# A change to a kernel

A Trainium2 kernel in raw Bass. Each change is traced through the code before it is run; then its result is given, and at the end why.

## The inputs

From the reference program:

~~~python
kernel_name = 'mk_macaron_d2_jaxref_r8_a1fea6'
~~~

The reference program's inputs, by name, type and shape:

~~~text
L0_attn_x: float32 [2, 1024, 128]
L0_attn_Wq: float32 [128, 128]
L0_attn_bq: float32 [128]
L0_attn_Wk: float32 [128, 128]
L0_attn_bk: float32 [128]
L0_attn_Wv: float32 [128, 1024]
L0_attn_bv: float32 [1024]
L0_attn_gamma: float32 [128]
L0_attn_beta: float32 [128]
L0_ffn_W_r: float32 [128, 128]
L0_ffn_W_k: float32 [128, 128]
L0_ffn_W_v: float32 [128, 128]
L0_ffn_mu_r: float32 [128]
L0_ffn_mu_k: float32 [128]
L1_attn_Wq: float32 [128, 128]
L1_attn_Wk: float32 [128, 128]
L1_attn_Wv: float32 [128, 128]
L1_attn_Wbeta: float32 [8, 128]
L1_attn_bbeta: float32 [8]
L1_attn_Walpha: float32 [8, 128]
L1_attn_balpha: float32 [8]
L1_attn_Wo: float32 [128, 128]
L1_attn_bo: float32 [128]
L1_ffn_Wr: float32 [128, 16]
L1_ffn_br: float32 [16]
L1_ffn_W1: float32 [16, 128, 128]
L1_ffn_b1: float32 [16, 128]
L1_ffn_g1: float32 [16, 128]
L1_ffn_be1: float32 [16, 128]
L1_ffn_W2: float32 [16, 128, 128]
L1_ffn_b2: float32 [16, 128]
~~~

## The kernel

This version passes the check below. Parts that the changes do not touch are left out, as marked.

~~~python
from contextlib import ExitStack
import concourse.bass as bass
from concourse import mybir
F32 = mybir.dt.float32
BF16 = mybir.dt.bfloat16
I32 = mybir.dt.int32
ACT = mybir.ActivationFunctionType
ALU = mybir.AluOpType
AX = mybir.AxisListType
P = 128
B, S = 2, 1024
NT = B * S // P
TB = NT // B
NH, DK = 8, 16
# ... lines 15 to 40 left out
def build(nc, A):
    with ExitStack() as ctx:
# ... lines 43 to 185 left out
        def norm_vector_stats(dve, vs, n, half, double, apply=True):
# ... lines 187 to 221 left out
        def norm_tensor(pe, n, half, groups=(0, 1)):
# ... lines 223 to 250 left out
        def norm_scalar_xt(act, n, half, permuted=False, affine=False):
# ... lines 252 to 258 left out
        def norm_vector_xt(dve, n, half, permuted=False, affine=False):
# ... lines 260 to 304 left out
        def ffn_tensor_r(pe, f, half):
            for q in (2 * half, 2 * half + 1):
                pe.wait_ge(f.mixed, f.mix0 + 4 * half + 3 + q % 2)
                if f.same("r", q, "k", q):
                    pe.wait_ge(f.relu, f.before + q + 1)
                elif half and f.same("r", q, "r", q - 2):
                    pe.wait_ge(f.rs, f.before + q - 1)
                for j in range(4):
                    at = 512 * (q % 2) + j * P
                    ins = pe.matmul(f.bank("r", q)[:, j * P:(j + 1) * P], f.xr[half][:, at:at + P], wc("ffn_r"),
                                    start=True, stop=True)
                ins.then_inc(f.r, 1)
        def ffn_tensor_v(pe, f, half):
            for q in (2 * half, 2 * half + 1):
                pe.wait_ge(f.ka, f.before + q + 1)
                if f.same("v", q, "r", q):
                    pe.wait_ge(f.rs, f.before + q + 1)
                elif half and f.same("v", q, "v", q - 2):
                    pe.wait_ge(f.done, f.before + q - 1)
                for j in range(4):
                    ins = pe.matmul(f.bank("v", q)[:, j * P:(j + 1) * P], f.ka_[q][:, j * P:(j + 1) * P], wc("ffn_v"),
                                    start=True, stop=True)
                ins.then_inc(f.v, 1)
        def ffn_scalar_k(act, f, half):
            for q in (2 * half, 2 * half + 1):
                act.wait_ge(f.k, f.before + q + 1)
                nc.scalar.activation(f.relu_[q], f.bank("k", q), ACT.Relu).then_inc(f.relu, 1)
                act.wait_ge(f.relu, f.before + q + 1)
                nc.scalar.activation(f.ka_[q], f.relu_[q], ACT.Square).then_inc(f.ka, 1)
        def ffn_scalar_r(act, f, half):
            for q in (2 * half, 2 * half + 1):
                act.wait_ge(f.r, f.before + q + 1)
                nc.scalar.activation(f.gate_[q], f.bank("r", q), ACT.Tanh, scale=0.5).then_inc(f.rs, 1)
        def ffn_vector_add(dve, vs, f, half):
            for q in (2 * half, 2 * half + 1):
                dve.wait_ge(f.rs, f.before + q + 1)
                dve.wait_ge(f.v, f.before + q + 1)
                nc.vector.scalar_tensor_tensor(out=f.t_[q], in0=f.gate_[q], scalar=1.0, in1=f.bank("v", q), op0=ALU.add,
                                               op1=ALU.mult).then_inc(f.done, 1)
                dve.wait_ge(f.done, f.before + q + 1)
                xq = x[:, 4 * q:4 * q + 4, :]
                nc.vector.scalar_tensor_tensor(
                    out=xq, in0=f.t_[q].rearrange("p (a b) -> p a b", a=4), scalar=0.25, in1=xq,
                    op0=ALU.mult, op1=ALU.add).then_inc(f.added, 1)
                dve.wait_ge(f.added, f.before + q + 1)
        NQ = 4
        a_qs = arena_b(0, B, NH, S)
        a_ks = arena_b(8192, B, NH, S)
        a_v = arena_f(16384, NT, NH, 32)
        a_p = arena_f(20480, 16, 512)
        a_parts = arena_b(20480, B, 6, S)
        a_f = [arena_f(26624 + 2048 * i, S) for i in range(2)]
        a_r = [arena_f(27648 + 2048 * i, S) for i in range(2)]
        a_sel = route_f(384, 2 * P).bitcast(BF16)[:, 0:4 * 64].rearrange("p (h c) -> p h c", h=4)
        a_ot = arena_f(28672, S)
        a_tmp = arena_f(29696, 2, 4, P // 2)
        a_nm = arena_f(30720, 2, 2, 16)
        a_nmr = arena_f(30784, NQ, 4)
        a_nmj = arena_f(30800, NQ, 4)
        a_nmb = arena_b(30816, 2, 48)
        a_nmt = arena_b(30864, 2, P)
        a_rd = arena_f(30992, 4, 4)
        class a:
            raw, f32 = sem("a_qk_product"), sem("a_qk_float")
            p1, r1, p2, p3 = sem("a_part1"), sem("a_rest1"), sem("a_part2"), sem("a_part3")
            vps, v = sem("a_values_product"), sem("a_values")
            stored = [sem(f"a_parts_stored{i}") for i in range(2 * B)]
            stack = [sem(f"a_stack{i}") for i in range(4)]
            onesv = sem("a_ones_set")
            mp, mpu = sem("a_ring_filled"), sem("a_ring_taken")
            sp, sel = sem("a_rows_selected"), sem("a_rows_in")
            mn, nm = sem("a_negmax"), sem("a_negmax_parts")
            nmrow = [sem(f"a_negmax_rows{i}") for i in range(2)]
            st, ex, av = sem("a_scores"), sem("a_probs"), sem("a_values_summed")
            ot_a, ot_v = sem("a_out_by_scalar"), sem("a_out_by_vector")
            otp, done = sem("a_out_turned"), sem("a_out_normalised")
        HEADS = [(b, h) for b in range(B) for h in range(NH)]
        NO = 2 * len(HEADS) // NQ
        def octet(o):
            b, h0 = HEADS[NQ * (o // 2)]
# ... lines 385 to 391 stand in the diff
                ring.append(("mp", o, k))
                if k == TURN_AFTER and o:
                    ring.append(("turn", o - 1, 0))
        ring.append(("turn", NO - 1, 0))
        turn_at = {o: i for i, (kind, o, k) in enumerate(ring) if kind == "turn"}
        last_mp = {o: i for i, (kind, o, k) in enumerate(ring) if kind == "mp" and k == 31}
        RING_FIRST = turn_at[0] + 4
        RING_OVER = 212
        NSC = 32 * NO
        FREE_FROM = 216
        def ring_upto(n):
            return min(len(ring), RING_FIRST + (n * (len(ring) - RING_FIRST) + RING_OVER - 1) // RING_OVER)
        def score_bank(n):
            return n % 3 if n < FREE_FROM else (n - FREE_FROM) % 4
        def att_tensor_project(pe, n, half):
            pe.wait_ge(n.xt_a, n.turned[half] + 1)
            pe.wait_ge(n.xt_v, n.turned[half] + 1)
            for i in range(2):
                att_tensor_qk(pe, half, i)
            att_tensor_v(pe, half)
        V_BANKS = (6, 4)
        def att_tensor_qk(pe, half, i, groups=(0, 1)):
            if half:
                pe.wait_ge(n1.xt_a, n1.turned[1] + 1)
                pe.wait_ge(n1.xt_v, n1.turned[1] + 1)
                pe.wait_ge(a.f32, 2 + i)
            for g in groups:
                ins = pe.matmul(ps[:, (0 if half else 2 * i) + g, :], wc(("att_q", "att_k")[i]),
                                xt[:, half, PAD + 512 * g:PAD + 512 * (g + 1)], start=True, stop=True)
            if 1 in groups:
                ins.then_inc(a.raw, 1)
        def att_tensor_v(pe, half, ts=tuple(range(TB))):
            pe.wait_ge(s_wvs, 2)
            if half:
                pe.wait_ge(a.sel, NSEL)
            for t in ts:
                ins = pe.matmul(ps[:, V_BANKS[half] + t // 4, (t % 4) * P:(t % 4 + 1) * P],
                                xt[:, half, PAD + t * P:PAD + (t + 1) * P], wvs[:, :], start=True, stop=True)
            if TB - 1 in ts:
                ins.then_inc(a.vps, 1)
        Q_PARTS, K_PARTS = (0, 0, 1, 2, 0, 1), (1, 2, 0, 0, 0, 1)
        NSEL = 3 * NQ
        SELECT_BANKS = (2, 4)
        def select_of(i):
            h, what = i // 3, i % 3
            if what == 0:
                return h, 0, Q_PARTS, 0, a_qs[0:96, 0, h, 0:512]
            return h, 3, K_PARTS, 512 * (what - 1), a_ks[0:96, 0, h, 512 * (what - 1):512 * what]
        def att_tensor_select(pe, i):
            h, first, parts, at, _ = select_of(i)
            if i == 0:
                pe.wait_ge(s_set, 9)
            if i < 2:
                pe.wait_ge(a.f32, 2)
                pe.wait_ge(a.p3, i + 1)
            else:
                pe.wait_ge(a.sel, i - 1)
            for c in range(3):
                one, two = parts[2 * c], parts[2 * c + 1]
                out = ps[32 * c:32 * c + 32, SELECT_BANKS[i % 2], :]
                if one == two:
                    ins = pe.matmul(out, a_sel[:, h, 16:48], a_parts[:, 0, first + one, at:at + 512], start=True, stop=True)
                else:
                    pe.matmul(out, a_sel[:, h, 32:64], a_parts[:, 0, first + one, at:at + 512], start=True, stop=False)
                    ins = pe.matmul(out, a_sel[:, h, 0:32], a_parts[:, 0, first + two, at:at + 512], start=False, stop=True)
            ins.then_inc(a.sp, 1)
        def att_scalar_select(act, i):
            act.wait_ge(a.sp, i + 1)
            nc.scalar.activation(select_of(i)[4], ps[0:96, SELECT_BANKS[i % 2], :], ACT.Copy).then_inc(a.sel, 1)
        def att_scalar_f32(act, half, i):
            u = 2 * half + i
            act.wait_ge(a.raw, u + 1)
            if half:
                act.wait_ge(a.r1, u - 1)
            bank = 0 if half else 2 * i
            nc.scalar.activation(a_f[i].rearrange("p (a b) -> p a b", a=2), ps[:, bank:bank + 2, :],
                                 ACT.Identity, bias=wc("bq" if i == 0 else "bk")).then_inc(a.f32, 1)
            act.wait_ge(a.f32, u + 1)
            nc.scalar.activation(a_parts[:, half, 3 * i, :], a_f[i], ACT.Copy).then_inc(a.p1, 1)
        def att_scalar_part2(act, half, i):
            u = 2 * half + i
            act.wait_ge(a.r1, u + 1)
            nc.scalar.activation(a_parts[:, half, 3 * i + 1, :], a_r[i], ACT.Copy).then_inc(a.p2, 1)
        def att_vector_rest(dve, half, i):
            u = 2 * half + i
            dve.wait_ge(a.p1, u + 1)
            if half:
                dve.wait_ge(a.p3, u - 1)
            nc.vector.tensor_tensor(a_r[i], a_f[i], a_parts[:, half, 3 * i, :], ALU.subtract).then_inc(a.r1, 1)
        def att_vector_part3(dve, half, i):
            u = 2 * half + i
            dve.wait_ge(a.r1, u + 1)
            dve.wait_ge(a.p2, u + 1)
            nc.vector.tensor_tensor(a_parts[:, half, 3 * i + 2, :], a_r[i], a_parts[:, half, 3 * i + 1, :],
                                    ALU.subtract).then_inc(a.p3, 1)
        def att_vector_values(dve, half):
            dve.wait_ge(a.vps, half + 1)
            nc.vector.tensor_tensor(
                a_v[:, TB * half:TB * (half + 1), :, 0:DK],
                ps[:, V_BANKS[half]:V_BANKS[half] + 2, :].rearrange("p a (b c d) -> p (a b) c d", b=4, c=NH),
                bc(bvs[:, :].rearrange("p (c d) -> p c d", c=NH).unsqueeze(1), [P, TB, NH, DK]),
                ALU.add).then_inc(a.v, 1)
        def att_sync_store(sp, b, i):
            for k, made in enumerate((a.p1, a.p2, a.p3)):
                sp.wait_ge(made, 2 * b + i + 1)
                sp.dma_start(scratch[b, i, :, k], a_parts[:, b, 3 * i + k, :]).then_inc(a.stored[2 * b + i], 16)
        def att_sync_back(sp, b, i, quad, first=0):
            hs = slice(NQ * quad, NQ * quad + NQ)
            sp.wait_ge(a.stored[2 * b + i], 48)
            dst, runs = ((a_qs, ((0, 1), (0, 1), (1, 2), (0, 2))), (a_ks, ((1, 2), (0, 1), (0, 1), (0, 2))))[i]
            at = 0
            for part, n in runs:
                sp.dma_start(dst[at:at + DK * n, b, hs, first:],
                             scratch[b, i, hs, part:part + n].rearrange("h k d s -> (k d) h s")[:, :, first:])\
                    .then_inc(a.stack[2 * b + quad], 16)
                at += DK * n
        def att_sync_negmax_rows(sp, first, last):
# ... lines 509 to 517 stand in the diff
            def ring_units(upto):
                while done.ring < upto:
                    u = done.ring
                    ahead(pe, u)
                    kind, o, k = ring[u]
                    b, h0, half = octet(o)
                    bank = RING_BANKS[u % 3]
                    if kind == "mp":
                        if o == 0 and k % 8 == 0:
                            pe.wait_ge(a.sel, 3 * (k // 8 + 1))
                        if o == 0 and k == 1:
                            pe.wait_ge(a.v, 1)
                        if k == 0 and o in STACKED:
                            pe.wait_ge(a.stack[o // 2], 16 * STACKED[o])
                        if u >= 3:
                            pe.wait_ge(a.mpu, u - 2)
                        h, j, keys = h0 + k // 8, 4 * half + k % 8 // 2, k % 2
                        pe.matmul(ps[:, bank, :], a_qs[0:96, b, h, j * P:(j + 1) * P],
                                  a_ks[0:96, b, h, keys * 512:(keys + 1) * 512], start=True, stop=True).then_inc(a.mp, 1)
                    else:
                        pe.wait_ge(a.nm, o + 1)
                        pe.wait_ge(a.mpu, u - 2)
                        pe.transpose(ps[0:48, bank, 0:64].bitcast(BF16), a_nmb[:, o % 2, :], identb[:, :])\
                            .then_inc(a.mp, 1)
                    done.ring += 1
            def scores(n):
# ... lines 544 to 550 stand in the diff
                    pe.wait_ge(a.ex, n - 2 if n < FREE_FROM + 3 else n - 3)
                pe.matmul(ps[:, score_bank(n), :], a_ks[0:99, b, h0 + h4, i * P:(i + 1) * P],
                          a_qs[0:99, b, h0 + h4, half * 512:(half + 1) * 512], start=True, stop=True).then_inc(a.st, 1)
            def values(step):
                o, i = step // 8, step % 8
                b, h0, half = octet(o)
                if i == 0 and o >= 2:
                    pe.wait_ge(a.done, o - 1)
                pe.wait_ge(a.ex, 4 * step + 4)
                for h4 in range(4):
                    ins = pe.matmul(ps[32 * h4:32 * h4 + 32, 4 + half, :], a_v[:, TB * b + i, h0 + h4, :],
                                    a_p[:, (4 * step + h4) % 16, :], start=(i == 0), stop=(i == 7))
                ins.then_inc(a.av, 1)
            def turn_out(o):
                pe.wait_ge(a.ot_v if o % 2 else a.ot_a, o // 2 + 1)
                at = 512 * (o % 2)
                for j in range(4):
                    ins = pe.transpose(ps[:, 4 + o % 2, j * P:(j + 1) * P], a_ot[:, at + j * P:at + (j + 1) * P], cc("ident"))
                ins.then_inc(a.otp, 1)
            ring_units(RING_FIRST)
            pe.wait_ge(a.v, 2)
            pe.wait_ge(l.centred, 2)
            for step in range(NSC // 4):
                o, i = step // 8, step % 8
                for h4 in range(4):
                    scores(4 * step + h4)
                    ring_units(ring_upto(4 * step + h4 + 1))
                    if h4 == 1 and i == 2 and o:
                        turn_out(o - 1)
                    if h4 == 2 and step:
                        values(step - 1)
                between(pe, step)
            values(NSC // 4 - 1)
            summed(pe)
            turn_out(NO - 1)
        def att_vector(dve, vs, between, in_last_octet, copied):
            class done:
                ring = 0
            def keys_joined(o):
                if o:
                    dve.wait_ge(a.nm, o)
                nc.vector.tensor_tensor(a_nmj[:, :, :].rearrange("p h j -> p (h j)"), a_nm[:, 0, o % 2, :], a_nm[:, 1, o % 2, :],
                                        ALU.min).then_inc(a.mn, 1)
            def ring_units(upto):
                while done.ring < upto:
                    u = done.ring
                    kind, o, k = ring[u]
# ... lines 598 to 604 stand in the diff
                                                negate=True).then_inc(a.mpu, 1)
                        if o == NO - 1 and k == 31:
                            dve.wait_ge(a.mpu, u + 1)
# ... lines 608 to 614 stand in the diff
                    between(dve, u)
            def out_copy(o):
                if o % 2:
                    dve.wait_ge(a.av, 8 * (o + 1))
                    if o >= 2:
                        dve.wait_ge(a.otp, o - 1)
                    nc.vector.tensor_copy(a_ot[:, 512:1024], ps[:, 5, :]).then_inc(a.ot_v, 1)
            def out_add(o):
                dve.wait_ge(a.otp, o + 1)
                b, h0, half = octet(o)
                v = ps[:, 4 + half, :].rearrange("p (j h e) -> p j h e", j=4, h=NQ)
                vs.step(nc.vector.reciprocal(a_rd[:, :, :], v[:, :, :, DK]))
                nc.vector.tensor_tensor(
                    a_tmp[:, half, :, :].rearrange("p h (j g) -> p j h g", j=4), v[:, :, :, 0:DK],
                    bc(a_rd[:, :, :].unsqueeze(3), [P, 4, NQ, DK]), ALU.mult).then_inc(a.done, 1)
                dve.wait_ge(a.done, o + 1)
                xq = x[:, TB * b + h0:TB * b + h0 + NQ, 64 * half:64 * (half + 1)]
                vs.step(nc.vector.tensor_tensor(xq, xq, a_tmp[:, half, :, :], ALU.add))
            ring_units(RING_FIRST)
            for o in range(NO):
                if o:
                    ring_units(ring_upto(32 * o + 4))
                    out_copy(o - 1)
                    ring_units(ring_upto(32 * o + 12))
                    if o < NO - 1:
                        out_add(o - 1)
                ring_units(ring_upto(32 * (o + 1)))
            in_last_octet(dve, vs, lambda: out_add(NO - 2))
            out_copy(NO - 1)
            copied()
            out_add(NO - 1)
        def att_scalar(act, between):
            for i in range(2 * B):
                act.wait_ge(a.stored[i], 48)
            for n in range(NSC):
                o, step = n // 32, n // 4
                between(act, n)
                if n % 64 == 38:
                    act.wait_ge(a.av, 8 * o)
                    if o >= 3:
                        act.wait_ge(a.otp, o - 2)
                    nc.scalar.activation(a_ot[:, 0:512], ps[:, 4, :], ACT.Copy).then_inc(a.ot_a, 1)
                if step >= 4:
                    act.wait_ge(a.av, step - 3)
                act.wait_ge(a.st, n + 1)
                nc.scalar.activation(a_p[:, n % 16, :], ps[:, score_bank(n), :], ACT.Exp, scale=0.25).then_inc(a.ex, 1)
            between(act, NSC)
        def att_pool_negmax(pool, gs, octets):
            for o in octets:
                pool.wait_ge(a.mn, o + 1)
# ... lines 665 to 671 stand in the diff
                nc.gpsimd.tensor_tensor(parts[:, 2, :], r1, parts[:, 1, :], ALU.subtract).then_inc(a.nm, 1)
                pool.wait_ge(a.nm, o + 1)
        def att_pool_set(pool):
            nc.gpsimd.memset(a_v[:, :, :, DK:32], 0.0).then_inc(a.onesv, 1)
            pool.wait_ge(a.onesv, 1)
            nc.gpsimd.memset(a_v[:, :, :, DK:DK + 1], 1.0).then_inc(a.onesv, 1)
        def att_sync_ones(sp, b):
            sp.dma_start(a_ks[96:99, b, :, :].rearrange("p h s -> p (h s)").rearrange("p (a c) -> p a c", c=P),
                         bc(onesb[0:3, :].unsqueeze(1), [3, NH * S // P, P])).then_inc(a.stack[2 * b], 16)
        NTL = 2 * S // P + NE - 1
        NGR = (NTL + 3) // 4
        LEAD = 3
        r_lg = route_f(0, TB, NE)
        r_t = route_f(128, TB, NE)
        r_hit = route_f(0, 2, TB, NE)
        r_oh = [route_f(256, 2, TB, NE), route_f(512, 2, TB, NE)]
        r_l2 = route_f(768, TB, NE)
        r_run = route_f(896, 8 + P)
        r_n = route_f(1032, NE).bitcast(I32)
        r_pad = route_f(1048, NE).bitcast(I32)
        r_base = route_f(1064, 1 + NE)
        r_off = route_f(1084, NE)
        r_u = route_f(1100, P)
        r_cnt = route_f(1228, 32)
        r_hot = route_f(1260, 2, 32)
        r_ohb = route_f(1324, 64).bitcast(BF16)
        r_e = [route_f(1388 + 32 * b, 4, TB) for b in range(B)]
        r_slot = [route_f(1452 + 16 * b, 2 * TB).bitcast(I32) for b in range(B)]
        r_tab = [route_f(1484 + 32 * b, 32).bitcast(I32) for b in range(B)]
        r_sel = [route_f(1548 + 64 * b, 2, 32) for b in range(B)]
        r_slotf = route_f(1676, 2 * TB)
        r_end = arena_f(19520, 32, NE)
        r_bias = arena_b(20032, 2, 3, P)
        r_tix = [route_f(1692 + b, 1).bitcast(I32) for b in range(B)]
        r_te = route_f(1694, NE)
        r_tc = route_f(1710, 1)
        t_xg = arena_f(0, B, NGR, 4, P)
        t_y = arena_f(8192, 4, 4, P)
        t_yg = arena_f(10240, B, 2, TB, P)
        t_xt = arena_f(14336, 2, 512)
        t_z = arena_f(15360, 4, 4, P)
        t_a = arena_f(17408, 2, 512)
        t_sq = arena_f(18432, 2, 4, P)
        t_ss = arena_f(19456, 2, 8)
        t_rs = arena_f(19472, 2, 8)
        TURN_IN_BANKS = (0, 1)
        HIDDEN_BANKS = (2, 3, 4, 5)
        TURN_BANK, OUT_BANK = 6, 7
        FILL_BANK = 2
        class Moe:
            logits, gap, gate = sem("e_logits"), sem("e_logit_gap"), sem("e_gate")
            hot, count = sem("e_one_hot"), sem("e_counts")
            base, slot, tab = sem("e_bases"), sem("e_slots"), sem("e_tile_table")
            turned, pick = sem("e_bases_turned"), sem("e_tile_one_hot")
            tix = sem("e_tile_experts")
            got, rows_got = [sem(f"e_bias_rows{b}") for b in range(B)], [sem(f"e_bias_rows_in{b}") for b in range(B)]
            gs, gsel = sem("e_scales_summed"), sem("e_scales_in")
            rows_sent = [sem(f"e_rows_sent{b}") for b in range(B)]
            added = sem("e_x_added")
            def __init__(self, i, b, n, banks):
                self.i, self.b, self.n = i, b, n
                self.logit_bank, self.count_bank = banks
                self.sent, self.bias, self.brow = self.rows_sent[b], self.got[b], self.rows_got[b]
                self.turn = i // B + 1
                self.all_sent = 16 * 2 * TB * (i // B + 1)
        class t:
            xg = [sem(f"t_rows_loaded{g}") for g in range(NGR)]
            xt, xtc = sem("t_rows_turned"), sem("t_rows_in")
            h, sq, sqr = sem("t_hidden"), sem("t_squared"), sem("t_squares_summed")
            z, zt, ac = sem("t_normed"), sem("t_normed_turned"), sem("t_gelu")
            y, yc = sem("t_out"), sem("t_out_copied")
            ys = [sem(f"t_out_stored{k}") for k in range(4)]
            yg = [sem(f"t_out_gathered{k}") for k in range(4)]
        def tiles_in(g):
            return min(4, NTL - 4 * (g % NGR))
        def moe_tensor_logits(pe, m, groups=(0, 1)):
            b = m.b
            for g in groups:
                pe.wait_ge(Raw.xt, 2 * m.i + 1 + g)
                for k in range(4 * g, 4 * g + 4):
# ... lines 752 to 1570 left out
        def _(sp):
# ... lines 1572 to 1607 left out
            for i, parts in enumerate((b1p, b2p)):
                sp.dma_start(bias_parts[:, i], parts[:, :, :]).then_inc(s_b1row, 16)
# ... lines 1610 to 1619 left out
        def out_bias_parts(steps):
            bo, rest = rc("bo")[0:96], route_f(0, P)[0:96]
            parts = [arena_b(31360 + P // 2 * i, P)[0:96] for i in range(3)]
            steps.step(nc.gpsimd.tensor_copy(parts[0], bo))
            steps.step(nc.gpsimd.tensor_tensor(rest, bo, parts[0], ALU.subtract))
            steps.step(nc.gpsimd.tensor_copy(parts[1], rest))
            steps.step(nc.gpsimd.tensor_tensor(parts[2], rest, parts[1], ALU.subtract))
            steps.step(nc.gpsimd.memset(bo3[:, :], 0.0))
            steps.step(nc.gpsimd.tensor_copy(bo3[0:1], parts[0][0:1]))
            steps.step(nc.gpsimd.tensor_copy(bo3[32:33], parts[1][32:33]))
            nc.gpsimd.tensor_copy(bo3[64:65], parts[2][64:65]).then_inc(s_set, 1)
# ... lines 1631 to 1959 left out
    half = DK // 2
# ... lines 1961 to 1999 left out
~~~

## The check

Each version is built for the chip and then run in the instruction-level simulator with its race detector on. The run must end, and the outputs must be finite and agree with the reference within bounds. A version can fail by a data race, a semaphore race, a deadlock, NaN or inf, wrong values, a read of memory that it has not written, or a refusal by the build. The simulator fills memory that was never written with NaN and refuses most reads of bytes that still belong to an earlier tile.

## Change 1, to the kernel above

~~~diff
--- before.py
+++ after.py
@@ -385,7 +385,7 @@
             return b, h0, o % 2
         STACKED = {1: 4 + 1, 2: 8, 4: 8 + 1, 6: 8}
         RING_BANKS = (3, 6, 7)
-        TURN_AFTER = 5
+        TURN_AFTER = 4
         ring = []
         for o in range(NO):
             for k in range(32):
@@ -509,9 +509,10 @@
             for o in range(first, last):
                 b, h0, half = octet(o)
                 sp.wait_ge(a.mpu, turn_at[o] + 1)
-                for k in range(NQ):
-                    sp.dma_start(a_qs[96:99, b, h0 + k, 512 * half:512 * (half + 1)].rearrange("i (j s) -> i j s", j=4),
-                                 a_nmt[12 * k:12 * k + 12, o % 2, :]).then_inc(a.nmrow[o % 2], 16)
+                for i in range(3):
+                    sp.dma_start(a_qs[96 + i:97 + i, b, h0:h0 + NQ, 512 * half:512 * (half + 1)]
+                                 .rearrange("i h (j s) -> (i h) j s", j=4),
+                                 a_nmt[16 * i:16 * i + 16, o % 2, :]).then_inc(a.nmrow[o % 2], 16)
         def att_tensor(pe, between, ahead, summed):
             class done:
                 ring = 0
@@ -544,7 +545,7 @@
                 o, i, h4 = n // 32, n % 32 // 4, n % 4
                 b, h0, half = octet(o)
                 if n % 32 == 0:
-                    pe.wait_ge(a.nmrow[o % 2], 16 * NQ * (o // 2 + 1))
+                    pe.wait_ge(a.nmrow[o % 2], 48 * (o // 2 + 1))
                 if n == FREE_FROM + 3:
                     pe.wait_ge(a.mpu, len(ring))
                 elif n >= 3:
@@ -598,7 +599,7 @@
                     bank = RING_BANKS[u % 3]
                     if kind == "mp":
                         dve.wait_ge(a.mp, u + 1)
-                        if k == 2 and o:
+                        if k == 0 and o:
                             dve.wait_ge(a.mpu, last_mp[o - 1] + 1)
                             keys_joined(o - 1)
                         nc.vector.tensor_reduce(a_nm[:, k % 2, o % 2, k // 2:k // 2 + 1], ps[:, bank, :], AX.X, ALU.max,
@@ -608,7 +609,7 @@
                             keys_joined(o)
                     else:
                         if o >= 2:
-                            dve.wait_ge(a.nmrow[o % 2], 16 * NQ * (o // 2))
+                            dve.wait_ge(a.nmrow[o % 2], 48 * (o // 2))
                         dve.wait_ge(a.mp, u + 1)
                         nc.vector.tensor_copy(a_nmt[0:48, o % 2, :], ps[0:48, bank, 0:64].bitcast(BF16)).then_inc(a.mpu, 1)
                     done.ring += 1
@@ -665,7 +666,7 @@
                 if o >= 2:
                     pool.wait_ge(a.mp, turn_at[o - 2] + 1)
                 nm, r1 = a_nmj[:, :, :], a_nmr[:, :, :]
-                parts = a_nmb[:, o % 2, :].rearrange("p (h i j) -> p i h j", h=NQ, i=3)
+                parts = a_nmb[:, o % 2, :].rearrange("p (i h j) -> p i h j", h=NQ, i=3)
                 gs.step(nc.gpsimd.tensor_copy(parts[:, 0, :], nm))
                 gs.step(nc.gpsimd.tensor_tensor(r1, nm, parts[:, 0, :], ALU.subtract))
                 gs.step(nc.gpsimd.tensor_copy(parts[:, 1, :], r1))
~~~

### Trace

1. Hunks in order.
 - `TURN_AFTER` 5 to 4: moves ring positions `turn_at`, `RING_FIRST` and `ring_upto`.
 - `att_sync_negmax_rows`: four copies of 12 partitions become three copies of 16, from `a_nmt` to rows 96..98 of `a_qs`, on `a.nmrow`.
 - `scores`: the wait becomes `48 * (o // 2 + 1)`.
 - `att_vector` `ring_units`: the join moves from `k == 2` to `k == 0` (`a_nm`, `a_nmj`, `a.mn`).
 - Turn branch: the wait becomes `48 * (o // 2)`.
 - `att_pool_negmax`: columns of `a_nmb` go from (h i j) to (i h j).

2. Ring positions. `NO = 2 * 16 // 4 = 8`, so there are 256 products and 8 turns, 264 units. Octet 0 is units 0..31. Octet 1 starts at 32, and turn(0) now follows k=4 at unit 37 (was 38). Octet 2 starts at 65 with turn(1) at 70. Octet 7 starts at 230 with turn(6) at 235, and turn(7) is 263. `RING_FIRST` = 41.

3. Do scores outrun the turns on the tensor queue? scores(0) follows 41 units, which include unit 37. `ring_upto(32)` = 41 + ceil(7136/212) = 75, past 70. `ring_upto(160)` = 41 + 169 = 210, past turn(5) at 202. `ring_upto(192)` = 41 + 202 = 243, past 235. `ring_upto(212)` = 264, so turn(7) is issued before scores(224), and `pe.wait_ge(a.mpu, len(ring))` at n=219 asks for 264 increments that all have issued producers. Every octet's turn precedes its first score.

4. Does vector stall against tensor? At octet o vector runs to `ring_upto(32o+4)` before `out_copy(o-1)`, which for an odd index needs `a.av` 8o. values(8o-1) comes at step 8o, h4=2, after `ring_upto(32o+3)` units. Its ring waits on `a.mpu` ask only for `u - 2`, which vector has passed. `out_add(o-1)` needs turn_out(o-1) at n=32o+9, behind `ring_upto(32o+10)`, while vector has run to `ring_upto(32o+12)`. No cycle arises there.

5. Is the join at k=0 early? For octet 1, k=0 is unit 32 and `last_mp[0]` is 31, so the wait is `a.mpu` 32. Only vector's reduces and copies increment `a.mpu`, and unit 31's reduce gives the 32nd. For octet 2, unit 65 waits for 65, given by unit 64. For octet 7, unit 230 waits for 230. The unit just before k=0 is always the previous k=31, as turns sit inside an octet. The Trainium skill's Vector page warns that DRAIN does not make a same-engine read-after-write safe; this semaphore wait covers it.

6. Can the join overwrite `a_nmj` while pool reads it? keys_joined(o-1) waits `a.nm` >= o-1, incremented by pool's last subtraction for octet o-2, which follows its stepped copies. For octet 7 that asks for 6. Pool's octet 5 needs `a.mn` 6 and `a.mp` past turn(3), both earlier. The last join waits for 7, and pool's octet 6 needs `a.mn` 7 and `a.mp` past turn(4), both earlier. The wait is reachable.

7. Turn(0) on tensor at unit 37 waits `a.nm` 1. The chain is reduce 31, join at unit 32, pool. Unit 32's product is issued before the turn, so the shorter gap costs no cycle. The bank is `RING_BANKS[37 % 3]` = 6, last used by unit 34, and `a.mpu` 35 covers its reader. `a_nmb[:, o % 2]` is rewritten only after `turn_at[o - 2] + 1` in `a.mp`. The bank and buffer are guarded.

8. Layout. `parts` is [p, 3, 4, 4], with `parts[:, 0, :]` shaped [p, 4, 4] like `a_nmj`. Column = 16i + 4h + j. The reduce stores k // 2 = 4h + j, consistent with `h0 + k // 8` and `4 * half + k % 8 // 2`. After the transpose, partition 16i + 4h + j holds part i. Copy i reads 16i..16i+15 in order h, j, s; the target traversal is h, then j, then s. For i=2: partitions 32..47 to row 98, 4 * 4 * 128 = 2048 elements on both sides. The old copy sent 12k + 4i + j to row 96+i of head k, so the same values land in the same places.

9. Counts. Three copies of 16 are 48 per octet. scores(0) waits 48, scores(64) for octet 2 waits 96, octet 7 waits 192 on parity 1, where octets 1, 3, 5, 7 give 4 * 48. Turn(2) waits 48 before overwriting slot 0, turn(7) waits 144. Can octets o and o+2 mix in one semaphore? Sync issues o+2 only after its turn's `a.mpu`, which follows vector's wait for the earlier full total. The three copies of one octet share a semaphore, but every wait asks for the full sum, so none is met by a partial set. Any further waits on `a.nmrow` would be in omitted lines.

10. Is the new target pattern legal? `a_qs[96 + i:97 + i, b, h0:h0 + NQ, ...]` has partition count 1; `(i h)` folds that unit dimension with four heads at step 1024 bf16 elements. By flat addressing the fold is exact: start in row 96+i, then 0, 1024, 2048, 3072 elements onward in that row. The Trainium skill's DMA page warns that the DGE takes the partition from dim 0; here dim 0 carries a head step, not a row step. If the builder or simulator took that step as a partition step, rows 97..99 would be hit wrongly or the copy refused. The printed lines do not show how it is lowered. Differing ranks are not new: the old copy paired [3, 4, 128] with [12, 128]. The question remains as a risk rather than a finding.

11. Do the writes meet other readers? Ring products read `a_qs[0:96]` only; scores read 0:99 after `a.nmrow`. Each octet writes its own b, h0..h0+3 and half, so scores of other octets read other columns. That access is ordered.

12. `ahead` and vector's `between` callbacks take u, and their bodies are omitted; only units 37 and 38, and their counterparts in later octets, swap kind. The printed lines give no fault in order, count or value. The riskiest new access is the folded write into row 96+i of `a_qs`, ordered by `a.mpu` at `turn_at[o] + 1` and the 48-count wait in `scores`; its unit partition dimension makes flat addressing right. The forecast is a pass, with a build refusal or misaddressing from that fold as the main doubt.

Verdict before the run: it passes the check (chance of passing: 75 in 100).

### Result

The version was refused by the build.

~~~text
AssertionError: Cannot rearrange SBTensorHandle or PSumTensorHandle across different partitions
  line 1998, in kernel: build(nc, A)
  line 1571, in build: @block.sync
  line 1595, in _: att_sync_negmax_rows(sp, 0, 1)
  line 514, in att_sync_negmax_rows: .rearrange("i h (j s) -> (i h) j s", j=4),
~~~

## Why change 1 failed

Another version passed the same check. Against the failing version:

~~~diff
--- before.py
+++ after.py
@@ -509,10 +509,9 @@
             for o in range(first, last):
                 b, h0, half = octet(o)
                 sp.wait_ge(a.mpu, turn_at[o] + 1)
-                for i in range(3):
-                    sp.dma_start(a_qs[96 + i:97 + i, b, h0:h0 + NQ, 512 * half:512 * (half + 1)]
-                                 .rearrange("i h (j s) -> (i h) j s", j=4),
-                                 a_nmt[16 * i:16 * i + 16, o % 2, :]).then_inc(a.nmrow[o % 2], 16)
+                for k in range(NQ):
+                    sp.dma_start(a_qs[96:99, b, h0 + k, 512 * half:512 * (half + 1)].rearrange("i (j s) -> i j s", j=4),
+                                 a_nmt[12 * k:12 * k + 12, o % 2, :]).then_inc(a.nmrow[o % 2], 16)
         def att_tensor(pe, between, ahead, summed):
             class done:
                 ring = 0
@@ -545,7 +544,7 @@
                 o, i, h4 = n // 32, n % 32 // 4, n % 4
                 b, h0, half = octet(o)
                 if n % 32 == 0:
-                    pe.wait_ge(a.nmrow[o % 2], 48 * (o // 2 + 1))
+                    pe.wait_ge(a.nmrow[o % 2], 16 * NQ * (o // 2 + 1))
                 if n == FREE_FROM + 3:
                     pe.wait_ge(a.mpu, len(ring))
                 elif n >= 3:
@@ -609,7 +608,7 @@
                             keys_joined(o)
                     else:
                         if o >= 2:
-                            dve.wait_ge(a.nmrow[o % 2], 48 * (o // 2))
+                            dve.wait_ge(a.nmrow[o % 2], 16 * NQ * (o // 2))
                         dve.wait_ge(a.mp, u + 1)
                         nc.vector.tensor_copy(a_nmt[0:48, o % 2, :], ps[0:48, bank, 0:64].bitcast(BF16)).then_inc(a.mpu, 1)
                     done.ring += 1
@@ -666,7 +665,7 @@
                 if o >= 2:
                     pool.wait_ge(a.mp, turn_at[o - 2] + 1)
                 nm, r1 = a_nmj[:, :, :], a_nmr[:, :, :]
-                parts = a_nmb[:, o % 2, :].rearrange("p (i h j) -> p i h j", h=NQ, i=3)
+                parts = a_nmb[:, o % 2, :].rearrange("p (h i j) -> p i h j", h=NQ, i=3)
                 gs.step(nc.gpsimd.tensor_copy(parts[:, 0, :], nm))
                 gs.step(nc.gpsimd.tensor_tensor(r1, nm, parts[:, 0, :], ALU.subtract))
                 gs.step(nc.gpsimd.tensor_copy(parts[:, 1, :], r1))
~~~

The message reports a refused `rearrange`. `a_qs[96 + i:97 + i, b, h0:h0 + NQ, ...]` keeps dimension 0, the partition dimension, with size 1. The pattern `"i h (j s) -> (i h) j s"` then merges that dimension with the four heads, which lie along the free axis, S = 1024 elements apart. The first call, `att_sync_negmax_rows(sp, 0, 1)`, meets it while the sync block is being built, at `i` = 0 on partition 96, so the assertion stops the build before any wait, count or value can matter.

The deciding rule comes from the message: a handle may not be rearranged across different partitions. A partition count of 1 does not exempt it. The Trainium skill's SBUF page has a related rule, stated for compute-engine operands: the partitions come from dim 0 alone and dim 0 must step exactly one row; the merged dim 0 would step by a head instead.

The repair restores `a_qs[96:99, b, h0 + k, ...].rearrange("i (j s) -> i j s", j=4)`. It picks one head by index and splits only the free axis, so `i` stays alone as dimension 0. This is a cure: the forbidden merge is gone.

On a chip. The build refuses this version, so no program exists and nothing reaches a chip.

The trace in hindsight. Step 10 went wrong, and step 12 repeated it. Step 10 asked whether the new pattern was legal, then answered "By flat addressing the fold is exact" and left the rest as "a risk rather than a finding". It assumed that a partition dimension of size 1 may be merged like any free dimension. Step 12 then let "its unit partition dimension makes flat addressing right" carry the pass. The printed code showed the danger: the old line names `i` alone and splits only `(j s)`, while the new one puts `i` inside `(i h)`. The SBUF page's dim 0 rule, beside the head step of 1024 that step 10 computed itself, made the merged dimension suspect, though that page does not state this build's refusal. Step 10 cited only the DMA page, and even named "the copy refused" without ranking it as likely.

The recounts in steps 2 to 9 hold: turns at 37, 70 and 235, `RING_FIRST` 41, `ring_upto` 75, 210, 243 and 264, and three copies of 16 giving 48. They concern what happens after a build, and this version had none.

To carry over. When a copy's SBUF access pattern is reshaped, check that the `rearrange` leaves the partition dimension by itself in dimension 0; merging it with a free dimension is refused here even when its size is 1 and the flat addresses come out right.
